# Attention output normalisation on the Vector engine: a one-element copy of the reciprocal row sums, with its own small SBUF buffer

A Trainium2 kernel in raw Bass, reviewed for correctness before it was run.

## The reference

~~~python
import numpy as np
import jax
import jax.numpy as jnp
def _softmax(x, axis=-1):
    return jax.nn.softmax(x, axis=axis)
def _gelu(x):
    return jax.nn.gelu(x, approximate=True)
def _silu(x):
    return jax.nn.silu(x)
def _sigmoid(x):
    return jax.nn.sigmoid(x)
def _layernorm(x, axis=-1, eps=1e-05):
    m = jnp.mean(x, axis=axis, keepdims=True)
    v = jnp.var(x, axis=axis, keepdims=True)
    return (x - m) / jnp.sqrt(v + eps)
def _scatter_add(tgt, idx, src, axis=0):
    return tgt.at[idx].add(src)
def _segment_sum(src, seg, n):
    return jax.ops.segment_sum(src, seg, n)
kernel_name = 'mk_metaformer_d2_conv_nhwc768_r4_4c4161'
def setup_inputs(seed: int=0):
    np.random.seed(seed)
    _w = jnp.asarray
    def _rec_inputs():
        import jax
        import jax.numpy as jnp
        _gk = jax.random.key(seed)
        x = -0.0002221 + 1 * jax.random.normal(jax.random.fold_in(_gk, 1), (8, 16, 16, 192), jnp.float32)
        return x
    x = _rec_inputs()
    def _L0_conv_setup():
        import jax, jax.numpy as jnp
        import numpy as np
        WS = 14
        NH = 12
        DIM = 192
        key = jax.random.key(seed)
        ks = jax.random.split(key, 6)
        hd = DIM // NH
        return {'x': jax.random.normal(ks[0], (8, 16, 16, DIM), jnp.float32), 'qkv_w': jax.random.normal(ks[1], (3 * DIM, DIM), jnp.float32) * 0.02, 'qkv_b': jnp.zeros((3 * DIM,), jnp.float32), 'proj_w': jax.random.normal(ks[2], (DIM, DIM), jnp.float32) * 0.02, 'proj_b': jnp.zeros((DIM,), jnp.float32), 'rel_pos_h': jax.random.normal(ks[3], (2 * WS - 1, hd), jnp.float32) * 0.02, 'rel_pos_w': jax.random.normal(ks[4], (2 * WS - 1, hd), jnp.float32) * 0.02}
    _L0_conv_all = _L0_conv_setup()
    _L0_conv_in = {k: v for k, v in _L0_conv_all.items() if k in ('qkv_w', 'qkv_b', 'proj_w', 'proj_b', 'rel_pos_h', 'rel_pos_w')}
    del _L0_conv_all
    def _L0_ffn_setup():
        import jax, jax.numpy as jnp
        import numpy as np
        B, S, D_IN, D_HID, D_OUT = (32, 128, 192, 768, 192)
        key = jax.random.key(seed)
        k1, k2, k3, k4 = jax.random.split(key, 4)
        init_k = float(np.sqrt(1.0 / D_IN))
        init_k2 = float(np.sqrt(1.0 / D_HID))
        x = jax.random.normal(k1, (B, S, D_IN), dtype=jnp.float32)
        in_weight = jax.random.uniform(k2, (D_HID, D_IN), dtype=jnp.float32, minval=-init_k, maxval=init_k)
        in_bias = jax.random.uniform(k3, (D_HID,), dtype=jnp.float32, minval=-init_k, maxval=init_k)
        out_weight = jax.random.uniform(k4, (D_HID, D_OUT), dtype=jnp.float32, minval=-init_k2, maxval=init_k2)
        return {'x': x, 'in_weight': in_weight, 'in_bias': in_bias, 'out_weight': out_weight}
    _L0_ffn_all = _L0_ffn_setup()
    _L0_ffn_in = {k: v for k, v in _L0_ffn_all.items() if k in ('in_weight', 'in_bias', 'out_weight')}
    del _L0_ffn_all
    def _L1_conv_setup():
        import jax, jax.numpy as jnp
        import numpy as np
        B, H, W, C = (16, 32, 16, 192)
        NB = 4
        BS = C // NB
        SCALE = 0.02
        def _crandn(key, shape):
            kr, ki = jax.random.split(key)
            return (SCALE * jax.random.normal(kr, shape) + 1j * SCALE * jax.random.normal(ki, shape)).astype(jnp.complex64)
        def _crelu(z):
            return jax.lax.complex(jax.nn.relu(z.real), jax.nn.relu(z.imag))
        key = jax.random.key(seed)
        ks = jax.random.split(key, 8)
        x = jax.random.normal(ks[0], (B, H, W, C), dtype=jnp.float32)
        w1 = _crandn(ks[1], (NB, BS, BS))
        b1 = _crandn(ks[2], (NB, BS))
        w2 = _crandn(ks[3], (NB, BS, BS))
        b2 = _crandn(ks[4], (NB, BS))
        lim = 1.0 / np.sqrt(C)
        Wb = jax.random.uniform(ks[5], (C, C), minval=-lim, maxval=lim, dtype=jnp.float32)
        bb = jax.random.uniform(ks[6], (C,), minval=-lim, maxval=lim, dtype=jnp.float32)
        return {'x': x, 'w1': w1, 'b1': b1, 'w2': w2, 'b2': b2, 'Wb': Wb, 'bb': bb}
    _L1_conv_all = _L1_conv_setup()
    _L1_conv_in = {k: v for k, v in _L1_conv_all.items() if k in ('w1', 'b1', 'w2', 'b2', 'Wb', 'bb')}
    del _L1_conv_all
    def _L1_ffn_setup():
        import jax, jax.numpy as jnp
        import numpy as np
        TOP_K = 2
        key = jax.random.key(seed)
        ks = jax.random.split(key, 5)
        B, S, D, H, E = (1, 512, 192, 768, 8)
        x = jax.random.normal(ks[0], (B, S, D), dtype=jnp.float32)
        gate_w = jax.random.normal(ks[1], (E, D), dtype=jnp.float32) * 0.02
        w1 = jax.random.normal(ks[2], (E, D, H), dtype=jnp.float32) * 0.02
        b1 = jnp.zeros((E, H), dtype=jnp.float32)
        w2 = jax.random.normal(ks[3], (E, H, D), dtype=jnp.float32) * 0.02
        b2 = jnp.zeros((E, D), dtype=jnp.float32)
        return {'x': x, 'gate_w': gate_w, 'w1': w1, 'b1': b1, 'w2': w2, 'b2': b2}
    _L1_ffn_all = _L1_ffn_setup()
    _L1_ffn_in = {k: v for k, v in _L1_ffn_all.items() if k in ('gate_w', 'w1', 'b1', 'w2', 'b2')}
    del _L1_ffn_all
    return {'x': x, 'L0_conv_qkv_w': _L0_conv_in['qkv_w'], 'L0_conv_qkv_b': _L0_conv_in['qkv_b'], 'L0_conv_proj_w': _L0_conv_in['proj_w'], 'L0_conv_proj_b': _L0_conv_in['proj_b'], 'L0_conv_rel_pos_h': _L0_conv_in['rel_pos_h'], 'L0_conv_rel_pos_w': _L0_conv_in['rel_pos_w'], 'L0_ffn_in_weight': _L0_ffn_in['in_weight'], 'L0_ffn_in_bias': _L0_ffn_in['in_bias'], 'L0_ffn_out_weight': _L0_ffn_in['out_weight'], 'L1_conv_w1': _L1_conv_in['w1'], 'L1_conv_b1': _L1_conv_in['b1'], 'L1_conv_w2': _L1_conv_in['w2'], 'L1_conv_b2': _L1_conv_in['b2'], 'L1_conv_Wb': _L1_conv_in['Wb'], 'L1_conv_bb': _L1_conv_in['bb'], 'L1_ffn_gate_w': _L1_ffn_in['gate_w'], 'L1_ffn_w1': _L1_ffn_in['w1'], 'L1_ffn_b1': _L1_ffn_in['b1'], 'L1_ffn_w2': _L1_ffn_in['w2'], 'L1_ffn_b2': _L1_ffn_in['b2']}
def reference(x, L0_conv_qkv_w, L0_conv_qkv_b, L0_conv_proj_w, L0_conv_proj_b, L0_conv_rel_pos_h, L0_conv_rel_pos_w, L0_ffn_in_weight, L0_ffn_in_bias, L0_ffn_out_weight, L1_conv_w1, L1_conv_b1, L1_conv_w2, L1_conv_b2, L1_conv_Wb, L1_conv_bb, L1_ffn_gate_w, L1_ffn_w1, L1_ffn_b1, L1_ffn_w2, L1_ffn_b2):
    import jax
    import jax.numpy as jnp
    def _L0_conv_ref(x, qkv_w, qkv_b, proj_w, proj_b, rel_pos_h, rel_pos_w):
        import jax, jax.numpy as jnp
        import numpy as np
        WS = 14
        NH = 12
        DIM = 192
        B, H, W, C = x.shape
        ws, nh = (WS, NH)
        hd = C // nh
        scale = hd ** (-0.5)
        pad_h = -H % ws
        pad_w = -W % ws
        xp = jnp.pad(x, ((0, 0), (0, pad_h), (0, pad_w), (0, 0)))
        Hp, Wp = (H + pad_h, W + pad_w)
        nwh, nww = (Hp // ws, Wp // ws)
        win = xp.reshape(B, nwh, ws, nww, ws, C).transpose(0, 1, 3, 2, 4, 5)
        win = win.reshape(B * nwh * nww, ws, ws, C)
        Bw = win.shape[0]
        N = ws * ws
        qkv = win.reshape(Bw, N, C) @ qkv_w.T + qkv_b
        qkv = qkv.reshape(Bw, N, 3, nh, hd).transpose(2, 0, 3, 1, 4)
        qkv = qkv.reshape(3, Bw * nh, N, hd)
        q, k, v = (qkv[0], qkv[1], qkv[2])
        attn = jnp.einsum('bnd,bmd->bnm', q * scale, k)
        coords = jnp.arange(ws)[:, None] - jnp.arange(ws)[None, :] + (ws - 1)
        Rh = rel_pos_h[coords]
        Rw = rel_pos_w[coords]
        rq = q.reshape(Bw * nh, ws, ws, hd)
        rel_h = jnp.einsum('bhwc,hkc->bhwk', rq, Rh)
        rel_w = jnp.einsum('bhwc,wkc->bhwk', rq, Rw)
        attn = (attn.reshape(-1, ws, ws, ws, ws) + rel_h[:, :, :, :, None] + rel_w[:, :, :, None, :]).reshape(-1, N, N)
        attn = jax.nn.softmax(attn, axis=-1)
        out = (attn @ v).reshape(Bw, nh, ws, ws, hd).transpose(0, 2, 3, 1, 4)
        out = out.reshape(Bw, ws, ws, C)
        out = out @ proj_w.T + proj_b
        xo = out.reshape(B, nwh, nww, ws, ws, C).transpose(0, 1, 3, 2, 4, 5)
        xo = xo.reshape(B, Hp, Wp, C)
        return xo[:, :H, :W, :]
    def _L0_ffn_ref(x, in_weight, in_bias, out_weight):
        import jax, jax.numpy as jnp
        import numpy as np
        B, S, D_IN, D_HID, D_OUT = (32, 128, 192, 768, 192)
        lead = x.shape[:-1]
        xt = x.reshape(-1, in_weight.shape[1])
        h = jax.nn.gelu(jnp.einsum('td,hd->th', xt, in_weight) + in_bias, approximate=False)
        out = jnp.einsum('th,ho->to', h, out_weight)
        return out.reshape(*lead, out_weight.shape[1])
    def _L1_conv_ref(x, w1, b1, w2, b2, Wb, bb):
        import jax, jax.numpy as jnp
        import numpy as np
        B, H, W, C = (16, 32, 16, 192)
        NB = 4
        BS = C // NB
        SCALE = 0.02
        def _crandn(key, shape):
            kr, ki = jax.random.split(key)
            return (SCALE * jax.random.normal(kr, shape) + 1j * SCALE * jax.random.normal(ki, shape)).astype(jnp.complex64)
        def _crelu(z):
            return jax.lax.complex(jax.nn.relu(z.real), jax.nn.relu(z.imag))
        Bsz, Hh, Ww, Cc = x.shape
        nb, bs = (w1.shape[0], w1.shape[1])
        bias = x @ Wb.T + bb
        xb = x.reshape(Bsz, Hh, Ww, nb, bs)
        xf = jnp.fft.rfftn(xb, axes=(1, 2), norm='ortho')
        y = jnp.einsum('bhwnd,ndk->bhwnk', xf, w1) + b1
        y = _crelu(y)
        y = jnp.einsum('bhwnd,ndk->bhwnk', y, w2) + b2
        out = jnp.fft.irfftn(y, s=(Hh, Ww), axes=(1, 2), norm='ortho')
        return out.reshape(Bsz, Hh, Ww, Cc) + bias
    def _L1_ffn_ref(x, gate_w, w1, b1, w2, b2):
        import jax, jax.numpy as jnp
        import numpy as np
        TOP_K = 2
        B, S, D = x.shape
        E, _, H = w1.shape
        T = B * S
        K = TOP_K
        xf = x.reshape(T, D)
        logits = xf @ gate_w.T
        probs = jax.nn.softmax(logits, axis=-1)
        top_w, top_i = jax.lax.top_k(probs, K)
        top_w = top_w / (jnp.sum(top_w, axis=-1, keepdims=True) + 1e-09)
        flat_e = top_i.reshape(-1)
        flat_w = top_w.reshape(-1)
        tok_idx = jnp.repeat(jnp.arange(T), K)
        order = jnp.argsort(flat_e)
        se = flat_e[order]
        pt = tok_idx[order]
        pw = flat_w[order]
        counts = jax.ops.segment_sum(jnp.ones(T * K, jnp.int32), se, num_segments=E)
        starts = jnp.concatenate([jnp.zeros((1,), jnp.int32), jnp.cumsum(counts)[:-1]])
        pos = jnp.arange(T * K) - starts[se]
        cap = T * K
        padded = jnp.zeros((E, cap, D), x.dtype).at[se, pos].set(xf[pt])
        hidden = jax.nn.gelu(jnp.einsum('ecd,edh->ech', padded, w1) + b1[:, None, :], approximate=False)
        out = jnp.einsum('ech,ehd->ecd', hidden, w2) + b2[:, None, :]
        expert_out = out[se, pos] * pw[:, None]
        final = jnp.zeros((T, D), x.dtype).at[pt].add(expert_out)
        return final.reshape(B, S, D)
    def _gn(v, G=32, eps=1e-05):
        B_, H_, W_, C_ = v.shape
        g = v.reshape(B_, H_, W_, G, C_ // G)
        m = jnp.mean(g, axis=(1, 2, 4), keepdims=True)
        s = jnp.var(g, axis=(1, 2, 4), keepdims=True)
        return ((g - m) / jnp.sqrt(s + eps)).reshape(v.shape)
    def _ln_c(v, eps=1e-06):
        m = jnp.mean(v, axis=-1, keepdims=True)
        s = jnp.var(v, axis=-1, keepdims=True)
        return (v - m) / jnp.sqrt(s + eps)
    def _ln_t(v, eps=1e-05):
        m = jnp.mean(v, axis=-1, keepdims=True)
        s = jnp.var(v, axis=-1, keepdims=True)
        return (v - m) / jnp.sqrt(s + eps)
    def _to_tokens(v):
        B_, H_, W_, C_ = v.shape
        return v.reshape(B_, H_ * W_, C_)
    def _from_tokens(t, like):
        return t.reshape(like.shape)
    x = x + _L0_conv_ref(_ln_c(x), L0_conv_qkv_w, L0_conv_qkv_b, L0_conv_proj_w, L0_conv_proj_b, L0_conv_rel_pos_h, L0_conv_rel_pos_w)
    t = _to_tokens(x)
    t = t + _L0_ffn_ref(_ln_t(t), L0_ffn_in_weight, L0_ffn_in_bias, L0_ffn_out_weight)
    x = _from_tokens(t, x)
    x = x + _L1_conv_ref(_ln_c(x), L1_conv_w1, L1_conv_b1, L1_conv_w2, L1_conv_b2, L1_conv_Wb, L1_conv_bb)
    t = _to_tokens(x)
    t = t + _L1_ffn_ref(_ln_t(t), L1_ffn_gate_w, L1_ffn_w1, L1_ffn_b1, L1_ffn_w2, L1_ffn_b2)
    x = _from_tokens(t, x)
    return x
_drawn_inputs = setup_inputs
def setup_inputs(seed=0):
    import zlib
    import numpy as np
    out = dict(_drawn_inputs(seed))
    spreads = {'L0_conv_qkv_b': (0.0, 0.285),
     'L0_conv_proj_b': (0.0, 0.1),
     'L1_ffn_b1': (0.0, 0.437),
     'L1_ffn_b2': (0.0, 0.1)}
    factors = {'L0_conv_qkv_w': 7.385,
     'L0_conv_rel_pos_h': 8.0,
     'L0_conv_rel_pos_w': 8.0,
     'L0_ffn_in_bias': 3.302}
    for name, (base, spread) in spreads.items():
        noise = np.random.default_rng([zlib.crc32(name.encode()), seed]).standard_normal(out[name].shape)
        drawn = base * np.exp(spread * noise) if base else spread * noise
        out[name] = jnp.asarray(drawn.astype(out[name].dtype))
    for name, factor in factors.items():
        out[name] = (out[name] * factor).astype(out[name].dtype)
    return out
~~~

## The kernel before

This version passed the check below.

Parts that the change does not touch are left out, as marked.

~~~python
from contextlib import ExitStack
import concourse.bass as bass
from concourse import mybir
F32 = mybir.dt.float32
BF16 = mybir.dt.bfloat16
I32 = mybir.dt.int32
ALU = mybir.AluOpType
ACT = mybir.ActivationFunctionType
X = mybir.AxisListType.X
ds = bass.ds
P = 128
NIMG = 8
SIDE = 16
TOK = SIDE * SIDE
NTOK = NIMG * TOK
NT = NTOK // P
D = 192
C = 96
WS = 14
WIN = WS * WS
NH = 12
HD = 16
NPAIR = NH // 2
MAINC = WS * SIDE
EDGE = TOK - WIN
PAD0 = P
PAD1 = WIN - PAD0
KBLK = TOK + PAD1
KCOLS = PAD0 + NIMG * KBLK
HALF = 64
KROWS = HALF + 48
AUG = 48
HID = 768
HT = HID // P
FREQ = SIDE * (SIDE // 2 + 1)
FT = FREQ // 2
NE = 8
NTILE = 39
NSLOT = NTILE * P
GROUPS = NT // 4
DX = D + 2
XB = 4
BIG = -1.0e30
MAX_AT = [range(3 * j, min(3 * j + 3, 20)) for j in range(7)] + [range(0)] * 3
def metaformer(nc, a, out):
    with ExitStack() as ctx:
        def sb(name, shape, dt=F32, stack=ctx):
            return stack.enter_context(nc.sbuf_tensor(name, shape, dt))
        def sem(name):
            return ctx.enter_context(nc.semaphore(name))
        def dram(name, shape, dt=F32):
            return nc.dram_tensor(name, shape, dt, kind="Internal").ap()
        ps = ctx.enter_context(nc.psum_tensor("ps", [P, 8, 512], F32))
        q_d = [dram(f"q_d{k}", (D, NTOK), dt) for k, dt in enumerate((F32, BF16))]
        k_d = [dram(f"k_d{k}", (D, KCOLS), dt) for k, dt in enumerate((F32, BF16))]
        rel_d = [[dram(f"rel{r}_d{k}", (NH * WS, NTOK), dt) for r in "hw"] for k, dt in enumerate((F32, BF16))]
        o_d = dram("o_d", (D, NTOK))
        xs_d = dram("xs_d", (NSLOT, DX))
        x = sb("x", [P, NT, D])
        ident = sb("ident", [P, P])
        stat = sb("stat", [P, NT, 6])
        mv = sb("mv", [P, NT, 2])
        rstd = sb("rstd", [P, NT])
        att = ExitStack()
        v_all = sb("v_all", [P, 2 * NIMG + NIMG + 1, D], stack=att)
        vp = sb("vp", [P, 2, 2 * NIMG + NIMG + 1, 2, 32], stack=att)
        qa = sb("qa", [KROWS, 2, NTOK], stack=att)
        qb = sb("qb", [KROWS, 2, NTOK], BF16, stack=att)
        ka = sb("ka", [KROWS, 2, 2, KCOLS], stack=att)
        kb = sb("kb", [KROWS, 2, 2, KCOLS], BF16, stack=att)
        negm = sb("negm", [P, 2, 32], stack=att)
        nege = sb("nege", [P, 2, 8], stack=att)
        mrow = sb("mrow", [32, 2, 98], stack=att)
        erow = sb("erow", [8, 2, P], stack=att)
        pre = ExitStack()
        qt = sb("qt", [C, 2, NTOK], stack=pre)
        relh = sb("relh", [C, WS, 84], stack=pre)
        relw = sb("relw", [C, WS, 84], stack=pre)
        lowq = sb("lowq", [C, 2, NTOK], BF16, stack=pre)
        proj = ExitStack()
        xn1 = sb("xn1", [P, 2, 2, D], stack=proj)
        xt1 = sb("xt1", [C + 1, 2, 2, KBLK], stack=proj)
        pad_x = sb("pad_x", [C + 1, 2, PAD0], stack=proj)
        wqkv = sb("wqkv", [C + 1, 2, 3 * D], stack=proj)
        kst = sb("kst", [C, 2, 2, KBLK], stack=proj)
        kpad = sb("kpad", [C, 2, PAD0], stack=proj)
        lowk = sb("lowk", [C, 2, 2, KBLK], BF16, stack=proj)
        lowp = sb("lowp", [C, 2, PAD0], BF16, stack=proj)
        proj.close()
        rels = sb("rels", [84, 2, NTOK], stack=pre)
        lowr = sb("lowr", [84, 2, NTOK], BF16, stack=pre)
        pre.close()
        pt = sb("pt", [98, 4, 2 * WIN], stack=att)
        pte = sb("pte", [P, 2, 2, NIMG * EDGE], stack=att)
        ot = sb("ot", [P, 2, 512], stack=att)
        rsum = sb("rsum", [P, 2, 512], stack=att)
        att.close()
        def memory(offset, end):
            pos = [offset]
            def place(name, shape, dt=F32):
                t = nc.alloc_sbuf_tensor_at(name, shape, dt, offset=pos[0])
                size = 4
                for n in shape[1:]:
                    size *= n
                pos[0] += -(-size // 32) * 32
                assert pos[0] <= end
                return t
            return place
        w1e = sb("w1e", [C + 1, NE, 2, HID])
        w2e = sb("w2e", [P, NE, HT, D])
        b2e = sb("b2e", [P, NE, D])
        up = memory(177152, 229376)
        ao = up("ao", [C + 1, 2, NTOK])
        wproj = up("wproj", [C + 1, 2, D])
        win = up("win", [C + 1, 2, HID])
        wout = up("wout", [P, HT, D])
        xt = up("xt", [C + 1, 2, 512])
        wb = up("wb", [C + 1, 2, D])
        dft = up("dft", [P, 2, 2 * FREQ])
        idft = up("idft", [FT, 2, 2, TOK])
        aw1 = up("aw1", [C, 2, 3, C])
        aw2 = up("aw2", [C, 2, 2, 2, C])
        ab1 = up("ab1", [C, 2, 2])
        ab2 = up("ab2", [FT, 4 * C])
        down = memory(122048, 177152)
        xn = down("xn", [P, 4, D])
        xf = down("xf", [C, 2, 2, 2, FREQ])
        y1 = down("y1", [C, 2, 2, 2, FREQ])
        y2 = down("y2", [FT, 2, 2, 4 * C])
        ht = down("ht", [P, HT, 512])
        gate = down("gate", [C, 2, NE])
        tri = down("tri", [P, P])
        ones = down("ones", [P, P])
        rev = down("rev", [P, NT, NE])
        step128 = down("step128", [P, NE, 40])
        scan0 = down("scan0", [P, NE, NT])
        cmp40 = down("cmp40", [P, NE, 40])
        tab_f = down("tab_f", [1, 40, NE])
        texp = down("texp", [1, 40])
        texp_i = down("texp_i", [1, 40], I32)
        slot_i = down("slot_i", [P, 2, NT], I32)
        places = down("places", [P, NT])
        place_i = down("place_i", [P, 2], I32)
        g = {n: down("g_" + n, [P, NT, NE]) for n in
             ("logit", "sub", "exp", "prob", "eq", "one1", "one2", "rest", "both", "tot", "cum", "slot", "t")}
        v16 = {n: down("v_" + n, [P, NT]) for n in ("max", "sum", "rsum", "m1", "k1", "m2", "k2", "den", "rden",
                                                    "w1", "w2", "s1", "s2")}
        v8 = {n: down("e_" + n, [P, NE]) for n in ("cnt", "padded", "start", "end")}
        xst = down("xst", [C + 1, 2, P])
        xnm = memory(177152, 177152 + 4 * 2 * NTOK)("xnm", [P, NT, DX])
        over_ht = memory(122048 + 4 * (4 * D + 2 * 4 * 2 * FREQ + 16 * C), 122048 + 34 * 1024)
        xs = over_ht("xs", [P, XB, DX])
        hs = over_ht("hs", [P, HID])
        hts = over_ht("hts", [P, HT, P])
        ys = over_ht("ys", [P, 2, D])
        yb = over_ht("yb", [P, D])
        names = ("x_in w1_in w2_in w3_in "
                 "stat_ok aggr_ok var_ok sd_ok rstd_ok ones_ok zero_ok "
                 "n1 t1 xt1_ok q1_ps k1_ps v1_ps q1_ok k1_ok v1_ok k1_out0 k1_out1 q1_out kp_out vset "
                 "rel_ps relh_ok relw_ok rel_out0 rel_out1 low_ok k1_low q1_low c_low q_zero "
                 "const_in lb0 lb1 lf0 lf1 v_pair vones "
                 "m_ps m_red m_turned m_row_ok m_in t_ps t_exp pv o_rec o_shuf o_ok o_out "
                 "ao_in ao_last p_ps res n4 t4 xt4_ok h_ps h_ok f_ps "
                 "a_x a_xf a_p1 a_y1 a_p2 a_y2 a_out moe_in xz "
                 "gchain g_n g_t g_xt g_ps g_exp g_both g_rank g_slot g_tab g_w2 sc0 sc1 sc2 slots_in res_out "
                 "xs_in0 xs_in1 xs_in2 xs_in3 e_t e_xt e_h e_g e_ht e_hts e_y e_yb e_place e_ys added")
        s = {n: sem(n) for n in names.split()}
        from_one = ("xt1_ok q1_ok k1_ok k1_low v1_ok t1 k1_out0 k1_out1 o_ok t_exp pv o_out res t4 f_ps "
                    "a_x a_y2 a_out e_ys").split()
        block = ctx.enter_context(nc.Block())
        def rel_done(eng, r):
            eng.wait_ge(s[("relh_ok", "relw_ok")[r % 2]], (8, 5)[r % 2] * (r // 2 + 1))
        def keys_stored(eng):
            for k in range(2):
                eng.wait_ge(s[f"k1_out{k}"], 1 + 16 * 4 * (NIMG // 2))
            eng.wait_ge(s["kp_out"], 64)
        def rel_copies(eng, copy, r):
            kind = r % 2
            out_ = rels[:, kind, :].rearrange("p (b t) -> p b t", b=NIMG)
            for j in range(4):
                eng.wait_ge(s["rel_ps"], 4 * r + j + 1)
                bank = ps[0:84, 4 * kind + j, :]
                if kind == 0:
                    rows = bank.rearrange("p (r x) -> p r x", r=4)
                    n = NIMG * WS
                    copy(out_[:, :, 4 * WS * j:4 * WS * (j + 1)].rearrange("p b (r w) -> p r b w", r=4),
                         rows[:, :, 0:n].rearrange("p r (b w) -> p r b w", b=NIMG), "relh_ok")
                    copy(out_[:, :, MAINC + 8 * j:MAINC + 8 * (j + 1)].rearrange("p b (r w) -> p r b w", r=4),
                         rows[:, :, n:P].rearrange("p r (b w) -> p r b w", b=NIMG), "relh_ok")
                else:
                    cols = bank.rearrange("p (r b h) -> p r b h", r=4, b=NIMG)
                    full = out_[:, :, 0:MAINC].rearrange("p b (h w) -> p w b h", w=WS)
                    if j < 3:
                        copy(full[:, 4 * j:4 * j + 4], cols, "relw_ok")
                    else:
                        copy(full[:, 12:14], cols[:, 0:2], "relw_ok")
                        copy(out_[:, :, MAINC:].rearrange("p b (h w) -> p w b h", w=2), cols[:, 2:4], "relw_ok")
        def key_cols(b):
            return PAD0 + b * KBLK
        @block.sync
        def _(sp):
            for name in from_one:
                sp.sem_inc(s[name], 1)
            for j in range(4):
                sp.dma_start(x[:, 4 * j:4 * j + 4, :], a["xp"].rearrange("t p d -> p t d")[:, 4 * j:4 * j + 4, :]
                             ).then_inc(s["x_in"], 16)
            for dst, name in ((ident, "ident"), (wqkv, "wqkv"), (relh, "relh"), (relw, "relw")):
                sp.dma_start(dst[:], a[name]).then_inc(s["w1_in"], 16)
            sp.wait_ge(s["zero_ok"], 7)
            sp.wait_ge(s["q_zero"], 1)
            for n in range(2):
                for e in range(2):
                    sp.dma_start(qa[e * HALF + 44:e * HALF + 48, n, :], a["qconst"]).then_inc(s["const_in"], 16)
                    sp.dma_start(ka[e * HALF + 16:e * HALF + 48, n, e, :], a["kconst"]).then_inc(s["const_in"], 16)
            sp.dma_start(xs_d.rearrange("(t p) d -> t p d", p=P),
                         a["free_rows"].unsqueeze(0).broadcast_to([NTILE, P, DX])).then_inc(s["slots_in"], 16)
            with sp.Fori(0, NIMG // 2) as it:
                for u in range(2):
                    sp.wait_ge(s["k1_low"], 1 + 2 * it + u + 1)
                    for gq in range(2):
                        sp.dma_start(k_d[0][gq * C:(gq + 1) * C, ds(PAD0 + KBLK * u + it * (2 * KBLK), KBLK)],
                                     kst[:, u, gq, :]).then_inc(s[f"k1_out{u}"], 16)
                        sp.dma_start(k_d[1][gq * C:(gq + 1) * C, ds(PAD0 + KBLK * u + it * (2 * KBLK), KBLK)],
                                     lowk[:, u, gq, :]).then_inc(s[f"k1_out{u}"], 16)
            sp.wait_ge(s["q1_ok"], 1 + NIMG)
            for gq in range(2):
                sp.dma_start(q_d[0][gq * C:(gq + 1) * C, :], qt[:, gq, :]).then_inc(s["q1_out"], 16)
            sp.wait_ge(s["q1_low"], 1)
            for gq in range(2):
                sp.dma_start(q_d[1][gq * C:(gq + 1) * C, :], lowq[:, gq, :]).then_inc(s["q1_out"], 16)
            sp.wait_ge(s["k1_ok"], 1 + NIMG + 1)
            sp.wait_ge(s["k1_low"], 1 + NIMG + 1)
            for gq in range(2):
                sp.dma_start(k_d[0][gq * C:(gq + 1) * C, 0:PAD0], kpad[:, gq, :]).then_inc(s["kp_out"], 16)
                sp.dma_start(k_d[1][gq * C:(gq + 1) * C, 0:PAD0], lowp[:, gq, :]).then_inc(s["kp_out"], 16)
            for r in range(4):
                gq, kind = r // 2, r % 2
                rel_done(sp, r)
                sp.dma_start(rel_d[0][kind][gq * 84:(gq + 1) * 84, :], rels[:, kind, :]).then_inc(s[f"rel_out{kind}"], 16)
                sp.wait_ge(s["low_ok"], r + 1)
                sp.dma_start(rel_d[1][kind][gq * 84:(gq + 1) * 84, :], lowr[:, kind, :]).then_inc(s[f"rel_out{kind}"], 16)
            def load_pair(p, n, low):
                Q, K = (qb, kb) if low else (qa, ka)
                for e in range(2):
                    r = e * HALF
                    sq = s[("lb" if low else "lf") + str(n)]
                    sp.dma_start(Q[r:r + HD, n, :], q_d[low][ds(HD * e + 2 * HD * p, HD), :]).then_inc(sq, 16)
                    for kind in range(2):
                        sp.dma_start(Q[r + HD + WS * kind:r + HD + WS * (kind + 1), n, :],
                                     rel_d[low][kind][ds(WS * e + 2 * WS * p, WS), :]).then_inc(sq, 16)
                    sp.dma_start(K[r:r + HD, n, e, :], k_d[low][ds(HD * e + 2 * HD * p, HD), :]).then_inc(sq, 16)
            def max_rows(p, n):
# ... lines 253 to 435 left out
                    if tu < 4:
                        e, k = tu // 2, tu % 2
                        nc.scalar.activation(pte[:, e, k, :], ps[:, 2 + tu % 2, 0:NIMG * EDGE], ACT.Exp
                                             ).then_inc(s["t_exp"], 1)
                    else:
                        if tu % 2 == 0:
                            act.wait_ge(s["pv"], 1 + 10 * p + (j - 1 if j >= 4 else 0))
                        nc.scalar.activation(pt[:, (tu - 4) % 4, :], ps[0:98, 2 + tu % 2, 0:2 * WIN], ACT.Exp
                                             ).then_inc(s["t_exp"], 1)
            def turn_max(p, n):
                act.wait_ge(s["m_turned"], p + 1)
                nc.scalar.activation(mrow[:, n, :], ps[0:32, 4, 0:98], ACT.Copy).then_inc(s["m_row_ok"], 1)
                nc.scalar.activation(erow[:, n, :], ps[0:8, 4, P:2 * P], ACT.Copy).then_inc(s["m_row_ok"], 1)
            turn_max(0, 0)
            with act.Fori(0, NPAIR // 2 - 1) as it:
                for n in range(2):
                    exps(2 * it + n, n, True)
            exps(NPAIR - 2, 0, True)
            exps(NPAIR - 1, 1, False)
            def turned_tokens(group):
                act.wait_ge(s["t4"], 1 + group + 1)
                for c in range(2):
                    copy(xt[0:C, c, :], ps[0:C, c, :], "xt4_ok")
            def gelus(it):
                for m in range(HT):
                    act.wait_ge(s["h_ps"], it * HT + m + 1)
                    if m == 0:
                        act.wait_ge(s["f_ps"], 1 + it * 2)
                    nc.scalar.activation(ht[:, m, :], ps[:, 2 + m % 3, :], ACT.Gelu).then_inc(s["h_ok"], 1)
            def spectrum(it):
                for k in range(4):
                    act.wait_ge(s["a_x"], 1 + it * 4 + k + 1)
                    copy(xf[:, k // 2, k % 2, :, :].rearrange("p r f -> p (r f)"), ps[0:C, 2 + k, 0:2 * FREQ], "a_xf")
                turned_tokens(GROUPS + it)
                for k in range(4):
                    act.wait_ge(s["a_p1"], it * 4 + k + 1)
                    nc.scalar.activation(y1[:, k // 2, k % 2, :, :].rearrange("p i f -> p (i f)"),
                                         ps[0:C, 2 + k, 0:2 * FREQ], ACT.Relu,
                                         bias=ab1[:, k // 2, k % 2:k % 2 + 1]).then_inc(s["a_y1"], 1)
            deviation(0, NT // 2)
            act.wait_ge(s["ones_ok"], 2)
            turned_tokens(0)
            deviation(NT // 2, NT)
            with act.Fori(0, GROUPS - 1) as it:
                gelus(it)
                turned_tokens(it + 1)
            gelus(GROUPS - 1)
            deviation(0, NT - 4)
            deviation(NT - 4, NT)
            with act.Fori(0, GROUPS - 1) as it:
                spectrum(it)
            spectrum(GROUPS - 1)
            deviation(0, NT - 4)
            for j in range(GROUPS - 1):
                turned_tokens(2 * GROUPS + j)
            deviation(NT - 4, NT)
            turned_tokens(3 * GROUPS - 1)
            act.wait_ge(s["gchain"], 3)
            nc.scalar.activation(g["exp"][:], g["sub"][:], ACT.Exp).then_inc(s["g_exp"], 1)
            def gelu(j):
                for h in range(2):
                    act.wait_ge(s["e_h"], 2 * j + h + 1)
                    nc.scalar.activation(hs[:, 384 * h:384 * h + 384], ps[:, 1 + h, 0:384], ACT.Gelu
                                         ).then_inc(s["e_g"], 1)
            def turned(j):
                act.wait_ge(s["e_t"], j + 1)
                copy(xst[0:C, :, :], ps[0:C, 0, 0:2 * P].rearrange("p (c t) -> p c t", c=2), "e_xt")
            act.wait_ge(s["xz"], 2)
            turned(0)
            gelu(0)
            turned(1)
            with act.Fori(0, (NTILE - 3) // XB) as it:
                for u in range(XB):
                    gelu(XB * it + u + 1)
                    turned(XB * it + u + 2)
            gelu(NTILE - 2)
            turned(NTILE - 1)
            gelu(NTILE - 1)
        @block.vector
        def _(dve):
            def stats(t):
                nc.vector.bn_stats(stat[:, ds(t, 1), :], x[:, ds(t, 1), :]).then_inc(s["stat_ok"], 1)
            mvf = mv[:].rearrange("p t k -> p (t k)")
            def normal(dst, t):
                return nc.vector.tensor_scalar(dst, x[:, ds(t, 1), :], mvf[:, ds(t * 2, 1)], rstd[:, ds(t, 1)],
                                               ALU.subtract, ALU.mult)
            parts, aggrs = [0], [0]
            def variances(n, lo, hi, eps):
                dve.wait_ge(s["stat_ok"], NT * (n - 1) + hi)
                for t in range(lo, hi):
                    nc.vector.bn_aggr(mv[:, t, :], stat[:, t, :]).then_inc(s["aggr_ok"], 1)
                aggrs[0] += hi - lo
                dve.wait_ge(s["aggr_ok"], aggrs[0])
                nc.vector.tensor_scalar(rstd[:, lo:hi], mv[:, lo:hi, 1], eps, None, ALU.add).then_inc(s["var_ok"], 1)
            def inv_std(lo, hi):
                parts[0] += 1
                dve.wait_ge(s["sd_ok"], parts[0])
                nc.vector.reciprocal(rstd[:, lo:hi], rstd[:, lo:hi]).then_inc(s["rstd_ok"], 1)
                dve.wait_ge(s["rstd_ok"], parts[0])
            nc.vector.memset(qa[:], 0.0).then_inc(s["q_zero"], 1)
            for t in range(NT):
                dve.wait_ge(s["x_in"], 64)
                stats(t)
            variances(1, 0, NT, 1e-6)
            inv_std(0, NT)
            with dve.Fori(0, NIMG // 2) as it:
                dve.wait_ge(s["t1"], 1 + it * 2)
                for k in range(4):
                    normal(xn1[:, k // 2, k % 2:k % 2 + 1, :], it * 4 + k).then_inc(s["n1"], 1)
                for u in range(2):
                    dve.wait_ge(s["k1_ps"], 2 * it + u + 1)
                    dve.wait_ge(s[f"k1_out{u}"], 1 + it * 64)
                    nc.vector.tensor_scalar(kst[:, u, :, :], ps[0:C, 3:5, 0:KBLK], HD ** -0.5, None, ALU.mult
                                            ).then_inc(s["k1_ok"], 1)
                    dve.wait_ge(s["k1_ok"], 1 + 2 * it + u + 1)
                    nc.vector.tensor_copy(lowk[:, u], kst[:, u]).then_inc(s["k1_low"], 1)
                    dve.wait_ge(s["v1_ps"], it * 4 + 2 * u + 1)
                    nc.vector.tensor_copy(v_all[0:98, ds(it * 4 + 2 * u, 2), :],
                                          ps[0:98, 5, 0:2 * D].rearrange("p (k d) -> p k d", k=2)).then_inc(s["v1_ok"], 1)
                    dve.wait_ge(s["v1_ps"], it * 4 + 2 * u + 2)
                    nc.vector.tensor_copy(v_all[:, ds(it * 2 + 2 * NIMG + u, 1), :], ps[:, 6, 0:D]).then_inc(s["v1_ok"], 1)
            dve.wait_ge(s["k1_ps"], NIMG + 1)
            nc.vector.tensor_scalar(kpad[:], ps[0:C, 3, 0:2 * PAD0].rearrange("p (g t) -> p g t", g=2), HD ** -0.5, None,
                                    ALU.mult).then_inc(s["k1_ok"], 1)
            dve.wait_ge(s["k1_ok"], 1 + NIMG + 1)
            nc.vector.tensor_copy(lowp[:], kpad[:]).then_inc(s["k1_low"], 1)
            dve.wait_ge(s["v1_ps"], 2 * NIMG + 1)
            nc.vector.tensor_copy(v_all[:, 3 * NIMG, :], ps[:, 5, 0:D]).then_inc(s["v1_ok"], 1)
            def copy(dst, src, done):
                nc.vector.tensor_copy(dst, src).then_inc(s[done], 1)
            for r in range(4):
                if r % 2 == 0:
                    if r >= 2:
                        dve.wait_ge(s["rel_out0"], 32)
                    keys_stored(dve)
                    rel_copies(dve, copy, r)
                rel_done(dve, r)
                if r >= 2:
                    dve.wait_ge(s[f"rel_out{r % 2}"], 32)
                copy(lowr[:, r % 2, :], rels[:, r % 2, :], "low_ok")
            def maxima(p, n, mu):
                dve.wait_ge(s["m_ps"], 20 * p + mu + 1)
                if mu < 16:
                    e, b = mu % 2, mu // 2
                    dst = negm[0:98, n, 16 * e + b:16 * e + b + 9:8]
                    src = ps[0:98, mu % 2, 0:2 * WIN].rearrange("p (q k) -> p q k", q=2)
                else:
                    e, hb = (mu - 16) // 2, mu % 2
                    dst = nege[:, n, 4 * e + 2 * hb:4 * e + 2 * hb + 2]
                    src = ps[:, mu % 2, :].rearrange("p (q k) -> p q k", q=2)
                nc.vector.tensor_reduce(dst, src, X, ALU.max, negate=True).then_inc(s["m_red"], 1)
            def outputs(p, k):
                dve.wait_ge(s["pv"], 1 + 10 * p + (6, 10)[k])
                nc.vector.reciprocal(rsum[:, k, :], ps[:, 5 + k, :]).then_inc(s["o_rec"], 1)
                dve.wait_ge(s["o_rec"], 2 * p + k + 1)
                nc.vector.stream_shuffle(rsum[:, k, :], rsum[:, k, :], list(range(HD, 32)) * 2).then_inc(s["o_shuf"], 1)
                dve.wait_ge(s["o_shuf"], 2 * p + k + 1)
                if k == 0:
                    dve.wait_ge(s["o_out"], 1 + 64 * p)
                nc.vector.tensor_tensor(ot[:, k, :], ps[:, 5 + k, :], rsum[:, k, :], ALU.mult).then_inc(s["o_ok"], 1)
            def pair(p, n, more):
                for j in range(10):
                    if more:
                        for mu in MAX_AT[j]:
                            maxima(p + 1, 1 - n, mu)
                    if j == 7:
                        outputs(p, 0)
                outputs(p, 1)
            for mu in range(20):
                maxima(0, 0, mu)
            with dve.Fori(0, NPAIR // 2 - 1) as it:
                for n in range(2):
                    pair(2 * it + n, n, True)
            pair(NPAIR - 2, 0, True)
            pair(NPAIR - 1, 1, False)
            def onto_residual(t, bank, made):
                xi = x[:, ds(t, 2), :]
                nc.vector.tensor_tensor(xi, xi, ps[:, bank, 0:2 * D].rearrange("p (k d) -> p k d", k=2), ALU.add
                                        ).then_inc(s["res"], 1)
                dve.wait_ge(s["res"], 1 + made + 1)
                for k in range(2):
                    stats(t + k)
            def normals(n):
                for k in range(4):
                    normal(xn[:, k:k + 1, :], n * 4 + k).then_inc(s["n4"], 1)
            def projected(images):
                for i in images:
                    dve.wait_ge(s["p_ps"], i + 1)
                    onto_residual(2 * i, 2 + i % 4, i)
            projected(range(0, 4))
            variances(2, 0, NT // 2, 1e-5)
            projected(range(4, 6))
            inv_std(0, NT // 2)
            normals(0)
            projected(range(6, 8))
            variances(2, NT // 2, NT, 1e-5)
            inv_std(NT // 2, NT)
            def residual(ready, base_res, it):
                for k in range(2):
                    dve.wait_ge(s[ready], 1 + it * 2 + k + 1)
                    onto_residual(it * 4 + 2 * k, 6 + k, base_res + it * 2 + k)
            with dve.Fori(0, GROUPS - 1) as it:
                dve.wait_ge(s["t4"], 1 + it + 1)
                normals(it + 1)
                residual("f_ps", NT // 2, it)
            variances(3, 0, NT - 4, 1e-6)
            inv_std(0, NT - 4)
            dve.wait_ge(s["t4"], 1 + GROUPS)
            normals(0)
            residual("f_ps", NT // 2, GROUPS - 1)
            variances(3, NT - 4, NT, 1e-6)
            inv_std(NT - 4, NT)
            def biases(it):
                for k in range(4):
                    dve.wait_ge(s["a_p2"], it * 4 + k + 1)
                    nc.vector.tensor_tensor(y2[:, k // 2, k % 2, :], ps[0:FT, 2 + k, 0:4 * C], ab2[:], ALU.add
                                            ).then_inc(s["a_y2"], 1)
            dve.wait_ge(s["w2_in"], 16 * 11)
            with dve.Fori(0, GROUPS - 1) as it:
                dve.wait_ge(s["a_x"], 1 + it * 4 + 4)
                normals(it + 1)
                biases(it)
                residual("a_out", NT, it)
            def token_rows(lo, hi):
                for t in range(lo, hi):
                    nc.vector.tensor_scalar(xnm[:, t, 0:D], x[:, t, :], mv[:, t, 0:1], rstd[:, t:t + 1],
                                            ALU.subtract, ALU.mult).then_inc(s["g_n"], 1)
            variances(4, 0, NT - 4, 1e-5)
            biases(GROUPS - 1)
            inv_std(0, NT - 4)
            token_rows(0, NT - 4)
            residual("a_out", NT, GROUPS - 1)
            variances(4, NT - 4, NT, 1e-5)
            inv_std(NT - 4, NT)
            token_rows(NT - 4, NT)
            chain = [0]
            def link(ins, wait=True):
                chain[0] += 1
                ins.then_inc(s["gchain"], 1)
                if wait:
                    dve.wait_ge(s["gchain"], chain[0])
            def per8(v):
                return v.unsqueeze(2).broadcast_to([P, NT, NE])
            tt, red = nc.vector.tensor_tensor, nc.vector.tensor_reduce
            dve.wait_ge(s["moe_in"], 16 * 7)
            nc.vector.tensor_copy(xnm[:, :, D + 1], places[:]).then_inc(s["g_n"], 1)
            dve.wait_ge(s["g_ps"], NT)
            link(nc.vector.tensor_copy(g["logit"][:], ps[:, 2, 0:NT * NE].rearrange("p (t e) -> p t e", e=NE)))
            link(red(v16["max"][:], g["logit"][:], X, ALU.max))
            link(tt(g["sub"][:], g["logit"][:], per8(v16["max"][:]), ALU.subtract))
            dve.wait_ge(s["g_exp"], 1)
            link(red(v16["sum"][:], g["exp"][:], X, ALU.add))
            link(nc.vector.reciprocal(v16["rsum"][:], v16["sum"][:]))
            link(tt(g["prob"][:], g["exp"][:], per8(v16["rsum"][:]), ALU.mult))
            def pick(p_, m, k_, one):
                link(red(v16[m][:], g[p_][:], X, ALU.max))
                link(tt(g["eq"][:], g[p_][:], per8(v16[m][:]), ALU.is_equal))
                link(tt(g["t"][:], g["eq"][:], rev[:], ALU.mult))
                link(red(v16[k_][:], g["t"][:], X, ALU.max))
                link(tt(g[one][:], rev[:], per8(v16[k_][:]), ALU.is_equal))
            pick("prob", "m1", "k1", "one1")
            link(nc.vector.scalar_tensor_tensor(g["rest"][:], g["one1"][:], -2.0, g["prob"][:], ALU.mult, ALU.add))
            pick("rest", "m2", "k2", "one2")
            link(tt(g["both"][:], g["one1"][:], g["one2"][:], ALU.add))
            tt(v16["den"][:], v16["m1"][:], v16["m2"][:], ALU.add).then_inc(s["g_both"], 1)
            dve.wait_ge(s["g_both"], 1)
            link(nc.vector.tensor_scalar(v16["den"][:], v16["den"][:], 1e-9, None, ALU.add))
            link(nc.vector.reciprocal(v16["rden"][:], v16["den"][:]))
            link(tt(v16["w1"][:], v16["m1"][:], v16["rden"][:], ALU.mult))
            link(tt(v16["w2"][:], v16["m2"][:], v16["rden"][:], ALU.mult))
            nc.vector.tensor_copy(xnm[:, :, D], v16["w1"][:]).then_inc(s["g_n"], 1)
            dve.wait_ge(s["g_rank"], 2)
            link(nc.vector.tensor_copy(g["tot"][:].rearrange("p t e -> p (t e)").rearrange("p (e t) -> p e t", e=NE),
                                       ps[:, 4, 0:NT * NE].rearrange("p (t e) -> p e t", e=NE)))
            tot2 = g["tot"][:].rearrange("p t e -> p (t e)")
            cum2 = g["cum"][:].rearrange("p t e -> p (t e)")
            link(nc.vector.tensor_tensor_scan(cum2, scan0[:].rearrange("p e t -> p (e t)"), tot2, 0.0, ALU.mult, ALU.add))
            cum_et = cum2.rearrange("p (e t) -> p e t", e=NE)
            link(nc.vector.tensor_copy(v8["cnt"][:], cum_et[:, :, NT - 1]))
            link(tt(cmp40[:], v8["cnt"][:].unsqueeze(2).broadcast_to([P, NE, 40]), step128[:], ALU.is_gt))
            link(red(v8["padded"][:], cmp40[:], X, ALU.add))
            link(nc.vector.tensor_scalar(v8["padded"][:], v8["padded"][:], float(P), None, ALU.mult))
            link(nc.vector.tensor_tensor_scan(v8["end"][:], ones[:, 0:NE], v8["padded"][:], 0.0, ALU.mult, ALU.add))
            link(tt(v8["start"][:], v8["end"][:], v8["padded"][:], ALU.subtract))
            link(tt(g["t"][:].rearrange("p t e -> p (t e)"), cum2, tot2, ALU.subtract))
            link(tt(g["slot"][:], g["t"][:].rearrange("p t e -> p (t e)").rearrange("p (e t) -> p t e", e=NE),
                    v8["start"][:].unsqueeze(1).broadcast_to([P, NT, NE]), ALU.add))
            link(tt(g["slot"][:], g["slot"][:], ps[:, 3, 0:NT * NE].rearrange("p (t e) -> p t e", e=NE), ALU.add))
            for k, one in enumerate(("one1", "one2")):
                link(tt(g["t"][:], g["slot"][:], g[one][:], ALU.mult))
                link(red(v16[f"s{k + 1}"][:], g["t"][:], X, ALU.add))
                nc.vector.tensor_copy(slot_i[:, k, :], v16[f"s{k + 1}"][:]).then_inc(s["g_slot"], 1)
            link(tt(tab_f[:], v8["end"][0:1].unsqueeze(1).broadcast_to([1, 40, NE]), tab_f[:], ALU.is_le))
            link(red(texp[:], tab_f[:], X, ALU.add))
            link(nc.vector.tensor_scalar(texp[:], texp[:], float(NE - 1), None, ALU.min))
            nc.vector.tensor_copy(texp_i[:], texp[:]).then_inc(s["g_tab"], 1)
            dve.wait_ge(s["g_tab"], 1)
            for k in range(2):
                half = slice(k * NT // 2, (k + 1) * NT // 2)
                dve.wait_ge(s[f"sc{k}"], 16 * NT // 2)
                nc.vector.tensor_copy(xnm[:, half, D], v16["w2"][:, half]).then_inc(s["g_w2"], 1)
            dve.wait_ge(s["w3_in"], 16 * (2 * NE + 1))
            def hidden(j):
                for h in range(2):
                    dve.wait_ge(s["e_ht"], 2 * j + h + 1)
                    nc.vector.tensor_copy(hts[:, 3 * h:3 * h + 3, :],
                                          ps[:, 3 + h, 0:3 * P].rearrange("p (k t) -> p k t", k=3)).then_inc(s["e_hts"], 1)
            def result(j, b, u, adds):
                e = dve.value_load(texp_i[0:1, ds(j, 1)], min_val=0, max_val=NE - 1)
                dve.wait_ge(s["e_y"], j + 1)
                nc.vector.tensor_tensor(yb[:], ps[:, 5, 0:D], b2e[:, ds(e, 1), :].rearrange("p o d -> p (o d)"),
# ... lines 747 to 1205 left out
def kernel(**inputs):
# ... lines 1207 to 1211 left out
    a = {k: nc.dram_tensor("in_" + k, z.shape, mybir.dt.from_np(z.dtype), kind="ExternalInput").ap()
         for k, z in arrays.items()}
    out = nc.dram_tensor("out", (NT + 1, P, D), F32, kind="ExternalOutput").ap()
# ... lines 1215 to 1220 left out
~~~

## The change

The `outputs` step inverts the softmax row sums from PSUM, shuffles them across the lanes and scales the attention output. The new version also keeps one element of the fresh reciprocals in a tiny SBUF buffer, `carry`, before the in-place shuffle replaces them. The copy is issued once the reciprocal has signalled `o_rec`, and the buffer is allocated with the other attention-phase storage.

~~~diff
--- before.py
+++ after.py
@@ -93,8 +93,9 @@
         pt = sb("pt", [98, 4, 2 * WIN], stack=att)
         pte = sb("pte", [P, 2, 2, NIMG * EDGE], stack=att)
         ot = sb("ot", [P, 2, 512], stack=att)
         rsum = sb("rsum", [P, 2, 512], stack=att)
+        carry = sb("carry", [1, 1], stack=att)
         att.close()
         def memory(offset, end):
             pos = [offset]
             def place(name, shape, dt=F32):
@@ -587,8 +588,9 @@
             def outputs(p, k):
                 dve.wait_ge(s["pv"], 1 + 10 * p + (6, 10)[k])
                 nc.vector.reciprocal(rsum[:, k, :], ps[:, 5 + k, :]).then_inc(s["o_rec"], 1)
                 dve.wait_ge(s["o_rec"], 2 * p + k + 1)
+                nc.vector.tensor_copy(carry[:], rsum[0:1, k, 0:1])
                 nc.vector.stream_shuffle(rsum[:, k, :], rsum[:, k, :], list(range(HD, 32)) * 2).then_inc(s["o_shuf"], 1)
                 dve.wait_ge(s["o_shuf"], 2 * p + k + 1)
                 if k == 0:
                     dve.wait_ge(s["o_out"], 1 + 64 * p)
~~~

## The check

The check is the build for the chip, then a run in the instruction-level simulator with its race detector on. The run must end, and the outputs must be finite and agree with the reference within bounds. The ways it can end:

A. it passes
B. a data race: two accesses to the same memory (SBUF, PSUM or DRAM) that nothing orders, a PSUM bank conflict among them
C. a semaphore race: a wait that different increments can meet, or an increment or clear that is not ordered with a wait and can change what the wait sees
D. deadlock or hang: instructions wait on each other for ever, whether the build finds the cycle, the simulator stops, or the run times out
E. NaN or inf turns up in an output or on the way
F. wrong values: finite, but they differ from the reference by more than the check allows
G. a read of memory that was never written or still holds another tile's data, or an access out of bounds
H. the build refuses the kernel: no space, an operand or instruction that the hardware rules do not allow, or a check of the builder such as low-precision accumulation
I. the chip stops the program with an error

## The review, before the run

**Allocation.**
- `carry` is placed after `rsum`. The end of `b2e` matches the hard-coded 122048 if the base is 16512.
- On that base the attention buffers end at 176032, so `carry` takes 176032 to 176064.
- `up` starts at 177152, so `ao` is clear. The `down` tensors end near 167968, and `w1e`, `w2e` and `b2e` end at 122048.
- The slot lies inside the dead `relw` (174976 to 179680), which `rsum` already overlays. The Vector engine passes `rel_done(dve, r)` for r = 3 before any `outputs`, so the relative-position matmuls are finished.
- No space or overlay fault is found.

**Operands.** Source and destination are both one fp32 element on partition 0 in SBUF. The copy is legal.

**Uninitialised data and numerics.** The copied element was written by the reciprocal. `carry` is never read, so no output depends on it. Values, NaN and rounding are as before.

**Semaphores.** The copy has no `then_inc`. `o_rec`, `o_shuf`, `o_ok` and `o_out` keep their counts: `2 * p + k + 1` still matches one increment per call over 6 pairs and 2 halves. No wait can be missed and no deadlock is added.

**Read after write into the copy.** `dve.wait_ge(s["o_rec"], 2 * p + k + 1)` stands between the reciprocal and the copy. This is ordered.

**Write after read on `rsum`, the place that deserves the least trust.**
- The copy reads `rsum[0:1, k, 0:1]`. The next instruction, `nc.vector.stream_shuffle(rsum[:, k, :], rsum[:, k, :], ...)`, writes that same element.
- The `o_rec` wait comes before the copy, so it says nothing about the copy's completion. The copy raises nothing that could be waited on.
- For p = 0, k = 0 the sequence is: reciprocal makes `o_rec` 1, wait for 1, copy unsignalled, shuffle issued. Only program order on one engine separates the last two.
- The Trainium skill's page "VectorE: DVE Perf Modes" says the drain between Vector instructions is not a data-visibility fence, and measures stale same-engine read-after-write without a semaphore.
- It reports no such measurement for write after read. In an in-order stream the earlier read would normally come first, so silicon would probably give the right value. A detector that orders accesses only through completion sees an unfinished read beside a write.

**Write after write on `carry`.**
- All 12 calls write the same four bytes.
- Between (p, 0) and (p, 1) the engine waits for `o_shuf`, which the shuffle raises and the copy does not. This orders the two copies only if a later instruction's completion is taken to cover an earlier one.

**Surrounding code.**
- The visible Vector code signals every instruction and closes same-engine reuse with a wait. `lowk` waits on `k1_ok`, and `link` waits on each step.
- A rewrite of `kst` is ordered by `k1_out`, which follows the `lowk` copy through `k1_low`.
- Reuse of `rsum` in the next pair goes through `pv`. That depends on the Tensor engine waiting on `o_ok`, in lines not shown, and the change leaves it alone.
- No visible same-engine overwrite relies on program order alone, so the passing version does not show that the detector accepts one.

**Other hazards.** No PSUM bank gains a reader. `ot` and its stores are unchanged. The copy is in both the looped and the unrolled pairs, and both behave alike.

The outcome rests on whether same-engine program order excuses the overwrite. If it does, the version passes, since nothing else changed.

Chances: A 0.41, B 0.54, C 0.01, D 0.01, E 0.005, F 0.005, G 0.01, H 0.01, I 0.00.

Forecast: B

## The result

The version failed with a data race.

~~~text
RaceCondition: Single-core race (core 0)
WRITE(rsum) without proper synchronization with prior op READ(rsum) which is DVE instruction #148, but this WRITE is only synchronized with DVE instructions through #147.
Prior Instruction I-2061 : DVE TensorCopy wait:S[o_rec]>=R[DVE_tmp_2058] out=[dt.float32@carry_set:[[1, 1], [1, 1]]] in=[dt.float32@rsum_set:[[1024, 1], [1, 1]]] 
Current Instruction I-2062 : DVE StreamShuffle out=[dt.float32@rsum_set:[[1024, 128], [1, 512]]] in=[dt.float32@rsum_set:[[1024, 128], [1, 512]]] mask=(16, 17, 18, 19, 20, 21, 22, 23, 24, 25, 26, 27, 28, 29, 30, 31, 16, 17, 18, 19, 20, 21, 22, 23, 24, 25, 26, 27, 28, 29, 30, 31)  update:S[o_shuf]++1
~~~

## The repair

A later version passed the same check. Against the failing version:

~~~diff
--- before.py
+++ after.py
@@ -583,19 +583,19 @@
                 else:
                     e, hb = (mu - 16) // 2, mu % 2
                     dst = nege[:, n, 4 * e + 2 * hb:4 * e + 2 * hb + 2]
                     src = ps[:, mu % 2, :].rearrange("p (q k) -> p q k", q=2)
                 nc.vector.tensor_reduce(dst, src, X, ALU.max, negate=True).then_inc(s["m_red"], 1)
             def outputs(p, k):
                 dve.wait_ge(s["pv"], 1 + 10 * p + (6, 10)[k])
                 nc.vector.reciprocal(rsum[:, k, :], ps[:, 5 + k, :]).then_inc(s["o_rec"], 1)
                 dve.wait_ge(s["o_rec"], 2 * p + k + 1)
-                nc.vector.tensor_copy(carry[:], rsum[0:1, k, 0:1])
+                nc.vector.tensor_copy(carry[:], ident[0:1, 0:1])
                 nc.vector.stream_shuffle(rsum[:, k, :], rsum[:, k, :], list(range(HD, 32)) * 2).then_inc(s["o_shuf"], 1)
                 dve.wait_ge(s["o_shuf"], 2 * p + k + 1)
                 if k == 0:
                     dve.wait_ge(s["o_out"], 1 + 64 * p)
                 nc.vector.tensor_tensor(ot[:, k, :], ps[:, 5 + k, :], rsum[:, k, :], ALU.mult).then_inc(s["o_ok"], 1)
             def pair(p, n, more):
                 for j in range(10):
                     if more:
                         for mu in MAX_AT[j]:
~~~

## Why

**Fault.** The change put an unsignalled reader of `rsum` directly in front of the instruction that overwrites it:

- `dve.wait_ge(s["o_rec"], 2 * p + k + 1)`
- `nc.vector.tensor_copy(carry[:], rsum[0:1, k, 0:1])`
- `nc.vector.stream_shuffle(rsum[:, k, :], rsum[:, k, :], ...)`

The copy reads element 0 of partition 0 in half `k`. The shuffle writes all 512 elements of that half on all 128 partitions, so the two overlap in those four bytes. The copy has no `then_inc`, and no wait stands between the two. The `o_rec` wait comes before the copy and covers the reciprocal and earlier Vector work, not the copy.

**Which trip.** The Vector instructions can be counted from the start of the block, with `NT` equal to 16.

| Code | Instructions | Total |
|---|---|---|
| `memset` of `qa` | 1 | 1 |
| `stats` | 16 | 17 |
| `variances` | 16 + 1 | 34 |
| `inv_std` | 1 | 35 |
| image loop, 4 trips of 4 + 8 | 48 | 83 |
| `kpad`, `lowp`, last `v_all` | 3 | 86 |
| `rel_copies` for r = 0 and 2, plus four `lowr` copies | 16 + 4 | 106 |
| `maxima` for the first pair | 20 | 126 |
| `maxima` inside the first `pair`, j = 0 to 6 | 20 | 146 |

At j = 7, `outputs(0, 0)` then issues the reciprocal as #147, the copy as #148 and the shuffle as #149. The message names the prior read as #148 and says the write is synchronised only "through #147". The check therefore stops at the first call of `outputs`, where the wait value is 1. The printed instructions agree: the copy carries the wait on `o_rec` and no update, and the shuffle carries `o_shuf` and no wait.

**Repair.** One line changes: the copy now reads `ident[0:1, 0:1]`. No access to `rsum` remains between the reciprocal and the shuffle. Within the call, the shuffle's write then has only the reciprocal to be ordered after, and the existing `o_rec` wait does that. The overlap is really gone, so this is a cure of the race and not a way of hiding it.

The repair does drop the stated purpose, since `carry` no longer holds a reciprocal. Nothing is lost in the result, because the change that introduced `carry` added no reader of it. The allocation of `carry` had nothing to do with the fault and stays. The `o_shuf` and `o_out` waits and the multiply into `ot` are unchanged.

The version before the change, with no copy at all, also passed, so deleting the copy is an equally good repair. To keep the original source, the copy could be given its own semaphore increment, with a wait for it before the shuffle (not run).

**Second suspicion.** All twelve calls write the same four bytes of `carry`, and the copy never signals. The repaired version keeps those writes and passes. This fits the "through #" wording: the detector takes the wait on `o_shuf` to cover the shuffle and every earlier Vector instruction, the copy among them.

**Not settled.** Only the first race is reported, so the run does not show whether later calls would be reported separately. They have the same code.

## On a chip

Nothing shown proves harm. The Trainium skill's page "VectorE: DVE Perf Modes" measures stale same-engine reads after writes without a semaphore, but it gives no measurement of a write overtaking an earlier read. In this kernel even a wrong value in `carry` could not reach the output, because the change added no reader of it.

## The review in hindsight

The forecast was right, and for the right reason. The deciding step was: "The `o_rec` wait comes before the copy, so it says nothing about the copy's completion." It named the exact pair that the tool reported, the copy and the shuffle on `rsum`, at p = 0 and k = 0.

It left open whether program order on one engine excuses an overwrite, and gave a pass 0.41 for that. The best evidence in the code was its own observation that every visible same-engine reuse is closed by a wait. The message settles the point: with no explicit drain between, the detector counts an earlier Vector instruction as finished only up to the last one whose completion was waited for.

Its condition for the repeated writes to `carry`, that a later completion must cover an earlier instruction, is met according to the repaired run. The address arithmetic for `carry` also holds on the review's assumed base of 16512: the attention buffers before `carry` end at 176032, and the repaired version, which keeps the allocation, passed. No real flaw is found.

## What to carry to other kernels

When a change slips an instruction between a wait and the next instruction, check what the new one reads as well as what it writes. Between two compute instructions of the Vector engine too, an overwrite of those bytes needs a wait that covers the new reader's completion or an explicit drain, because a wait placed before the reader covers only earlier work. In the repaired run the detector accepted a wait on a later Vector instruction as cover for an earlier one without an increment, but such a wait covers nothing before it is reached. Do not extend this to DMAs, whose later completion need not cover an earlier DMA, or to an increment on a nop, which can fire while earlier engine work is still in flight.
